# A change to a kernel

A Trainium2 kernel in Tile for eight cores. Each change is traced through the code before it is run; then its result is given, and at the end why.

## The inputs

From the reference program:

~~~python
kernel_name = 'mk_xattn_ffn_d1_seqx_r4_beda4d'
~~~

The reference program's inputs, by name, type and shape, before any split over the cores:

~~~text
x: bfloat16 [4, 512, 512]
ctx_1024: bfloat16 [4, 512, 256]
fside_BxSx2_0: bfloat16 [4, 512, 2]
L0_xattn_Wq: bfloat16 [512, 512]
L0_xattn_Wkv: bfloat16 [256, 1024]
L0_xattn_Wout: bfloat16 [512, 512]
L0_xattn_bout: bfloat16 [512]
L0_ffn_w1: bfloat16 [2048, 512]
L0_ffn_w2: bfloat16 [512, 2048]
L0_ffn_gamma: bfloat16 [512]
~~~

## The kernel

This version passes the check below.

~~~python
from contextlib import ExitStack
import ml_dtypes
import numpy as np
import concourse.bass as bass
import concourse.tile as tile
from concourse import mybir
from concourse.libnrt import PhysicalAddress, get_dma_mask_from_physical
F32 = mybir.dt.float32
F16 = mybir.dt.float16
BF = mybir.dt.bfloat16
ALU = mybir.AluOpType
ACT = mybir.ActivationFunctionType
AX = mybir.AxisListType
ENG = mybir.EngineType
MAGIC = 12582912.0
LIMIT = 240.0 * 240.0
GROUPS = [list(range(8))]
def input_shard_spec():
    b = ("core_a", "core_b")
    e = ("core_a", "core_b", "hbm")
    return {
        "x": (b, "hbm", None),
        "ctx_1024": (b, None, None),
        "fside_BxSx2_0": (b, None, None),
        "L0_ffn_w1": (e, None),
        "L0_ffn_w2": (None, e),
    }
def _consts():
    row = np.arange(128)
    bf = ml_dtypes.bfloat16
    f32c = np.zeros((128, 32), np.float32)
    f32c[:, 0:8] = np.tile(10000.0 ** (-np.arange(4) / 4.0) / (2 * np.pi), 2)[None, :]
    f32c[:, 8:12] = (row // 16 % 4)[:, None] == np.arange(4)[None, :]
    f32c[:, 12:20] = (row // 16)[:, None] == np.arange(8)[None, :]
    f32c[:, 20] = 1e-11
    sel = np.zeros((16, 2, 128), np.float32)
    d = row % 16
    sel[8 + d // 2, 0, row] = 1.0
    sel[d // 2, 1, row] = np.where(d % 2 == 0, -1.0, 1.0)
    return np.eye(128).astype(bf), f32c, sel.reshape(16, 256).astype(bf)
def kernel(tc, ins, outs):
    nc = tc.nc
    x, ctx, pos = ins["x"], ins["ctx_1024"], ins["fside_BxSx2_0"]
    Wq, Wkv, Wout = ins["L0_xattn_Wq"], ins["L0_xattn_Wkv"], ins["L0_xattn_Wout"]
    bout, w1, w2, gamma = ins["L0_xattn_bout"], ins["L0_ffn_w1"], ins["L0_ffn_w2"], ins["L0_ffn_gamma"]
    out = outs[0]
    identc, f32c, selc = _consts()
    seld = nc.inline_tensor(selc, name="selc")
    identd = nc.inline_tensor(identc, name="identc")
    f32d = nc.inline_tensor(f32c, name="f32c")
    V, P, S, T = nc.vector, nc.gpsimd, nc.scalar, nc.tensor
    with (
        tc.tile_pool(name="sb", bufs=1) as sb,
        tc.tile_pool(name="wk", bufs=2) as wk,
        tc.psum_pool(name="psq", bufs=2) as psq,
        tc.psum_pool(name="psu", bufs=1) as psu,
        tc.psum_pool(name="psm", bufs=1) as psm,
        ExitStack() as order_,
    ):
        every = {ENG.Activation, ENG.Pool, ENG.SP, ENG.DVE, ENG.PE}
        order_.enter_context(tc.manual_schedule(engines=every))
        def sbt(shape, dt, name):
            return sb.tile(shape, dt, name=name)
        once = {}
        def sb1(shape, dt, name):
            if name not in once:
                once[name] = sbt(shape, dt, name)
            return once[name]
        M = psm.tile([128, 512], F32, name="M")
        MK = [psm.tile([128, 512], F32, name=f"MK{i}") for i in range(2)]
        Ub = psu.tile([128, 512], F32, name="Ub")
        def mh(i, dt, n):
            return M[:, 256 * i : 256 * i + 256].bitcast(dt)[:, 0:n]
        ident = sbt([128, 128], BF, "ident")
        ident16 = sbt([128, 128], F16, "ident16")
        cst = sbt([128, 32], F32, "cst")
        sel = sbt([16, 256], BF, "sel")
        pos6 = sbt([128, 6, 2], BF, "pos6")
        xt = sbt([128, 2, 512], BF, "xt")
        ct = sbt([128, 4, 256], BF, "ct")
        wq = [sbt([128, 4, 256], BF, f"wq{i}") for i in range(2)]
        wk_ = [sbt([128, 2, 256], BF, f"wk_{i}") for i in range(2)]
        wv = sbt([128, 2, 512], BF, "wv")
        wo = sbt([128, 4, 512], BF, "wo")
        w1s = sbt([128, 2, 512], BF, "w1s")
        w2s = sbt([128, 4, 256], BF, "w2s")
        gam = sbt([128, 512], BF, "gam")
        bob = sbt([128, 512], BF, "bob")
        xb = sbt([128, 2, 512], BF, "xb")
        wkvv = Wkv.rearrange("(c p) f -> p c f", p=128)
        wqv = Wq.rearrange("(c p) f -> p c f", p=128)
        pid = S.partition_id()
        S.dma_start(out=pos6[:, 4:6, :], in_=pos[0, bass.ds((pid % 2) * 256, 256), :].rearrange("(p t) c -> p t c", t=2))
        D = nc.sync.dma_start
        D(out=xt[:], in_=x[0].rearrange("(p t) f -> p t f", t=2))
        D(out=cst[:], in_=f32d[:, :])
        D(out=pos6[:, 0:4, :], in_=pos[0].rearrange("(p t) c -> p t c", t=4))
        D(out=ct[:], in_=ctx[0].rearrange("(p t) f -> p t f", t=4))
        D(out=ident[:], in_=identd[:, :])
        D(out=sel[:], in_=seld[:, :])
        D(out=wk_[0][:], in_=wkvv[:, :, 0:256])
        D(out=wq[0][:], in_=wqv[:, :, 0:256])
        D(out=wv[:], in_=wkvv[:, :, 512:1024])
        D(out=wk_[1][:], in_=wkvv[:, :, 256:512])
        D(out=wq[1][:], in_=wqv[:, :, 256:512])
        D(out=w1s[:], in_=w1.rearrange("(c p) f -> p c f", p=128))
        D(out=w2s[:], in_=w2.rearrange("(c p) f -> p c f", p=128))
        D(out=wo[:], in_=Wout.rearrange("(c p) f -> p c f", p=128))
        D(out=bob[:], in_=bout[:].partition_broadcast(128))
        D(out=gam[:], in_=gamma[:].partition_broadcast(128))
        one = sbt([128, 1], F32, "one")
        blk = sbt([128, 8], BF, "blk")
        junk = sbt([128, 512], BF, "junk")
        vaug = sbt([128, 4, 32, 18], BF, "vaug")
        onesf = sbt([128, 128], F32, "onesf")
        maskb = sbt([128, 8, 128], BF, "maskb")
        warm = sbt([128, 512], BF, "warm")
        V.memset(warm[:], 0.0)
        V.memset(one[:], 0.0)
        V.memset(vaug[:, :, :, 16], 1.0)
        V.memset(onesf[:], 1.0)
        S.activation(junk[:, 0:1], one[:], ACT.Sin)
        for _ in range(8):
            T.matmul(Ub[:], lhsT=warm[:, 0:128], rhs=warm[:], start=True, stop=True)
        st = sbt([128, 2, 6], F32, "st")
        mv = sbt([128, 2, 2], F32, "mv")
        I32 = mybir.dt.int32
        def rsqrt_steps(y, hv, var, eps):
            tmp = sb1([128, 2], F32, "rsqrt")[:, 0 : y.free_size()]
            yield V.tensor_scalar(hv, var, eps, 0.5, ALU.add, ALU.mult)
            yield V.tensor_scalar(y.bitcast(I32), hv.bitcast(I32), -0.5, float(0x5F3759DF - 2**22), ALU.mult, ALU.add)
            for _ in range(2):
                yield V.tensor_tensor(tmp, y, y, ALU.mult)
                yield V.tensor_tensor(tmp, tmp, hv, ALU.mult)
                yield V.scalar_tensor_tensor(y, tmp, 1.5, y, ALU.subtract, ALU.mult)
        def rsqrt(*a):
            for _ in rsqrt_steps(*a):
                pass
        hv = sbt([128, 2], F32, "hv")
        ys = sbt([128, 2], F32, "ys")
        xc = sbt([128, 2, 512], BF, "xc")
        for t in range(2):
            V.bn_stats(st[:, t, :], xt[:, t, :])
        for t in range(2):
            V.bn_aggr(mv[:, t, :], st[:, t, :])
        turns = sbt([128, 6, 2, 8], F32, "turns")
        rnd = sbt([128, 96], F32, "rnd")
        tab = sbt([128, 6, 16], BF, "tab")
        V.tensor_tensor(turns[:, :, 0, :].rearrange("p t (c j) -> p t c j", c=2), pos6[:].unsqueeze(3).to_broadcast([128, 6, 2, 4]),
                        cst[:, 0:8].rearrange("p (c j) -> p c j", c=2).unsqueeze(1).to_broadcast([128, 6, 2, 4]), ALU.mult)
        V.tensor_scalar(turns[:, :, 1, :], turns[:, :, 0, :], 0.25, None, ALU.add)
        tf = turns[:].rearrange("p t s d -> p (t s d)")
        V.tensor_scalar(rnd[:], tf, MAGIC, MAGIC, ALU.add, ALU.subtract)
        V.tensor_tensor(rnd[:], tf, rnd[:], ALU.subtract)
        rstd = rsqrt_steps(ys[:], hv[:], mv[:, :, 1], 1e-5)
        wks = [sbt([128, 2, 128], BF, "wks0")]
        wqs = [sbt([128, 4, 128], BF, "wqs0")]
        def swap(dst, src, g0, g1):
            a, b = 128 * (g0 % 2), 128 * (g0 % 2) + 128 * (g1 - g0)
            for i in range(2):
                P.tensor_copy(dst[g0 // 2][:, :, a + i : b : 2], src[g0 // 2][:, :, a + 1 - i : b : 2])
        kTa = sbt([128, 4, 512], BF, "kTa")
        qTa = sbt([128, 4, 256], BF, "qTa")
        qma = sbt([128, 32, 256], BF, "qma")
        kT = [kTa[:, g, :] for g in range(4)]
        qT = [qTa[:, g, :] for g in range(4)]
        qm = [qma[:, 8 * g : 8 * g + 8, :] for g in range(4)]
        def mul(nm, g, p, tb, s, n):
            hold[nm, g, s] = wk.tile([128, n], BF, name=f"m{nm}{s}")
            V.tensor_tensor(hold[nm, g, s][:], p, tb[:, s, :], ALU.mult)
        def kp(g, s):
            w = (wk_, wks)[s][g // 2]
            for c in range(2):
                T.matmul(MK[s][:], lhsT=w[:, c, 128 * (g % 2) : 128 * (g % 2) + 128], rhs=cT[:, c, :], start=c == 0, stop=c == 1)
        def km(g, s):
            mul("k", g, MK[s][:], tabk, s, 512)
        def ka(g):
            V.tensor_tensor(kT[g], hold["k", g, 0][:], hold["k", g, 1][:], ALU.add)
        def qp(g, s):
            w = (wq, wqs)[s][g // 2]
            for c in range(4):
                T.matmul(M[:, 256 * s : 256 * s + 256], lhsT=w[:, c, 128 * (g % 2) : 128 * (g % 2) + 128], rhs=xT[:, c, :], start=c == 0, stop=c == 3)
        def qm_(g, s):
            mul("q", g, M[:, 256 * s : 256 * s + 256], tabq, s, 256)
        def qa(g):
            V.tensor_tensor(qT[g], hold["q", g, 0][:], hold["q", g, 1][:], ALU.add)
        def mask(g, t, h0=0, h1=8, E=V):
            E.tensor_tensor(qm[g][:, h0:h1, 128 * t : 128 * t + 128],
                            qT[g][:, 128 * t : 128 * t + 128].unsqueeze(1).to_broadcast([128, h1 - h0, 128]), maskb[:, h0:h1, :], ALU.mult)
        hold, vps = {}, {}
        pairs = [i ^ 1 for i in range(32)]
        def kpc(g, c):
            T.matmul(MK[0][:], lhsT=wk_[g // 2][:, c, 128 * (g % 2) : 128 * (g % 2) + 128], rhs=cT[:, c, :], start=c == 0, stop=c == 1)
        def qpc(g, c0, c1):
            for c in range(c0, c1):
                T.matmul(M[:, 0:256], lhsT=wq[g // 2][:, c, 128 * (g % 2) : 128 * (g % 2) + 128], rhs=xT[:, c, :], start=c == 0, stop=c == 3)
        def kmul(g, s):
            mul("k", g, MK[0][:], tabk, s, 512)
        def qmul(g, s):
            mul("q", g, M[:, 0:256], tabq, s, 256)
        def shuf(nm, g, n):
            hold[nm, g, 2] = wk.tile([128, n], BF, name=f"m{nm}2")
            V.stream_shuffle(hold[nm, g, 2][:], hold[nm, g, 1][:], pairs)
        def sub(nm, g, dst):
            V.tensor_tensor(dst[g], hold[nm, g, 0][:], hold[nm, g, 2][:], ALU.subtract)
        def vp(t, a):
            for c in range(2):
                T.matmul(a, lhsT=cT[:, c, 128 * t : 128 * t + 128], rhs=wv[:, c, :], start=c == 0, stop=c == 1)
            vps[t] = a
        def vev(t, E):
            E(vaug[:, t, :, 0:16], vps[t].rearrange("p (h d) -> p h d", d=16))
        Lt, Pt, U = {}, {}, {}
        order = [(0, 0), (1, 0), (0, 1), (1, 1), (0, 2), (0, 3), (1, 2), (1, 3)]
        steps = [(t, g, kt) for t, g in order for kt in range(4)]
        def qk(s):
            t, g, kt = steps[s]
            L = psq.tile([128, 2, 512], F32, name="L")
            for i in range(2):
                T.matmul(L[:, i, :], lhsT=kT[g][:, 128 * kt : 128 * kt + 128],
                         rhs=qm[g][:, 4 * i : 4 * i + 4, 128 * t : 128 * t + 128], start=True, stop=True)
            Lt[s] = L
        def ex(s):
            p = wk.tile([128, 8, 128], BF, name="Pt", bufs=3)
            S.activation(p[:].rearrange("p h q -> p (h q)"), Lt[s][:].rearrange("p a b -> p (a b)"), ACT.Exp, scale=0.25)
            Pt[s] = p
        def av(s):
            t, g, kt = steps[s]
            if kt == 0:
                U[t, g] = (MK[1], Ub)[s // 4 % 2][:, 0:136].rearrange("p (h d) -> p h d", d=17)
            for h in range(8):
                T.matmul(U[t, g][:, h, :], lhsT=Pt[s][:, h, :], rhs=vaug[:, kt, 8 * g + h, 0:17],
                         start=(kt == 0 and h == 0), stop=kt == 3, skip_group_check=True)
        an = sbt([128, 2, 512], BF, "an")
        aT = sbt([128, 4, 256], BF, "aT")
        def norm(t, g):
            u = U[t, g]
            rc = wk.tile([128, 8], F32, name="rc")
            V.reciprocal(rc[:], u[:, :, 16])
            V.tensor_tensor(an[:, t, 128 * g : 128 * g + 128].rearrange("p (h d) -> p h d", d=16), u[:, :, 0:16],
                            rc[:].unsqueeze(2).to_broadcast([128, 8, 16]), ALU.mult)
        def atr(t, g0, g1):
            if (t, g0) == (1, 3):
                pt = Ub[:, 272:336].bitcast(BF).rearrange("p (g q) -> p g q", g=1)
            else:
                pt = mh(1, BF, 128 * (g1 - g0)).rearrange("p (g q) -> p g q", q=128)
            for g in range(g0, g1):
                T.transpose(pt[:, g - g0, :], an[:, t, 128 * g : 128 * g + 128], ident[:])
            hold["a"] = pt
        def aev(t, g0, g1):
            V.tensor_copy(aT[:, g0:g1, 128 * t : 128 * t + 128], hold["a"])
        sqk = sbt([128, 4, 512], BF, "sqk")
        sqq = sbt([128, 4, 256], BF, "sqq")
        flag = sbt([1, 1], mybir.dt.int32, "flag")
        def sq(g):
            P.tensor_tensor(sqk[:, g, :], kT[g], kT[g], ALU.mult)
            P.tensor_tensor(sqq[:, g, :], qT[g], qT[g], ALU.mult)
        mx = sbt([128, 2], BF, "mx")
        mx2 = sbt([1, 2], F32, "mx2")
        def bound(i):
            if i == 0:
                for g in range(4):
                    for t in range(6):
                        src = sqk[:, g, 128 * t : 128 * t + 128] if t < 4 else sqq[:, g, 128 * (t - 4) : 128 * (t - 3)]
                        o = 32 * t + 8 * g
                        T.matmul(M[:, o : o + 8], lhsT=src, rhs=blk[:], start=True, stop=True)
            elif i == 1:
                V.tensor_reduce(mx[:, 0:1], M[:, 0:128], AX.X, ALU.max)
                V.tensor_reduce(mx[:, 1:2], M[:, 128:192], AX.X, ALU.max)
            elif i == 2:
                pt = mh(0, BF, 256)
                for j in range(2):
                    T.transpose(pt[0:1, 128 * j : 128 * j + 128], mx[:, j : j + 1], ident[:])
            else:
                V.tensor_reduce(mx2[:], mh(0, BF, 256)[0:1, :].rearrange("p (j q) -> p j q", j=2), AX.X, ALU.max)
                V.tensor_scalar(flag[:], mx2[:, 0:1], mx2[:, 1:2], LIMIT, ALU.mult, ALU.is_le)
        def with_max():
            fq = wk.tile([128, 256], BF, name="fq")
            fk = wk.tile([128, 512], BF, name="fk")
            fv = wk.tile([128, 4, 16], BF, name="fv")
            with tc.For_i(0, 32, 1) as h:
                V.tensor_copy(fq[:], qma[:, bass.ds(h, 1), :].rearrange("p o q -> p (o q)"))
                V.tensor_copy(fk[:], kTa[:, bass.ds(h // 8, 1), :].rearrange("p o k -> p (o k)"))
                V.tensor_copy(fv[:], vaug[:, :, bass.ds(h, 1), 0:16].rearrange("p k o d -> p k (o d)"))
                for t in range(2):
                    l = psq.tile([128, 512], F32, name="fl", tag="L")
                    T.matmul(l[:], lhsT=fq[:, 128 * t : 128 * t + 128], rhs=fk[:], start=True, stop=True)
                    nm = wk.tile([128, 1], F32, name="fnm")
                    sm = wk.tile([128, 1], F32, name="fsm")
                    rs = wk.tile([128, 1], F32, name="frs")
                    V.tensor_reduce(nm[:], l[:], AX.X, ALU.max)
                    V.tensor_scalar(nm[:], nm[:], -0.25, None, ALU.mult)
                    p = wk.tile([128, 512], BF, name="fp")
                    pT = wk.tile([128, 512], BF, name="fpT")
                    S.activation(p[:], l[:], ACT.Exp, bias=nm[:], scale=0.25, accum_out=sm[:])
                    pt = psq.tile([128, 512], BF, name="fpt", tag="L")
                    for k in range(4):
                        T.transpose(pt[:, 128 * k : 128 * k + 128], p[:, 128 * k : 128 * k + 128], ident[:])
                    V.tensor_copy(pT[:], pt[:])
                    u = M[:, 0:16]
                    for k in range(4):
                        T.matmul(u, lhsT=pT[:, 128 * k : 128 * k + 128], rhs=fv[:, k, :], start=k == 0, stop=k == 3)
                    V.reciprocal(rs[:], sm[:])
                    V.tensor_scalar(an[:, t, bass.ds(h * 16, 16)], u, rs[:], None, ALU.mult)
        W = {}
        ab = sbt([128, 2], F32, "ab")
        def wsum(i):
            w = (w1s if i == 0 else w2s)[:].rearrange("p a b -> p (a b)")
            V.tensor_reduce(ab[:, i : i + 1], w, AX.X, ALU.add, apply_absolute_value=True)
        def wgather():
            aball = sbt([128, 8, 2], F32, "aball")
            with tc.collective(replica_groups=GROUPS, shared_outs=[aball[:]], sems=1) as cc:
                (recv,) = cc.sems
                inc = cc.remote_dma_broadcast_einops(aball[:], ab[:], remote_sem=recv, repeat="R p f -> S p R f")
                cc.wait_inc(recv, inc, acquire=[aball[:]])
            W["aball"] = aball
        mean = sbt([128, 2], F32, "mean")
        mean127 = sbt([128, 2], F32, "mean127")
        sc = sbt([128, 2], F32, "sc")
        lim = sbt([128, 2, 2], F32, "lim")
        part = sbt([128, 2], F32, "part")
        def wpart():
            V.tensor_reduce(part[:], W["aball"][:].rearrange("p r f -> p f r"), AX.X, ALU.add)
        def wtot():
            T.matmul(M[:, 0:2], lhsT=onesf[:], rhs=part[:], start=True, stop=True)
        def wscale():
            V.tensor_scalar(mean[:], M[:, 0:2], 1.0 / (2048 * 512), 1e-5, ALU.mult, ALU.max)
            V.reciprocal(sc[:], mean[:])
            for j, f in enumerate((1.25, -1.25)):
                V.tensor_scalar(lim[:, j, :], mean[:], f, None, ALU.mult)
            V.tensor_scalar(mean127[:], mean[:], 1.0 / 127.0, None, ALU.mult)
        def wclip(i):
            w = (w1s if i == 0 else w2s)[:].rearrange("p a b -> p (a b)")
            W["c", i] = wk.tile([128, 1024], BF, name="wc")
            V.tensor_scalar(W["c", i][:], w, lim[:, 0, i : i + 1], lim[:, 1, i : i + 1], ALU.min, ALU.max)
        def wround(i):
            W["r", i] = wk.tile([128, 1024], F16, name="wr")
            V.tensor_scalar(W["r", i][:], W["c", i][:], sc[:, i : i + 1], 1536.0, ALU.mult, ALU.add)
            W["t", i] = sbt([128, 1024], BF, f"wt{i}")
        def wtr(i, h):
            pt = MK[0][:, 256 * h : 256 * h + 256].bitcast(F16)
            r = W["r", i]
            for j in range(4):
                if i == 0:
                    c, o = 2 * h + j // 2, j % 2
                    src = r[:, 512 * o + 128 * c : 512 * o + 128 * c + 128]
                else:
                    src = r[:, 256 * j + 128 * h : 256 * j + 128 * h + 128]
                T.transpose(pt[:, 128 * j : 128 * j + 128], src, ident16[:])
        def wev(i, h):
            pt = MK[0][:, 256 * h : 256 * h + 256].bitcast(F16)
            V.tensor_scalar(W["t", i][:, 512 * h : 512 * h + 512], pt, 1536.0, None, ALU.subtract)
        def wsend(i):
            ev = sbt([128, 8, 1024], BF, f"wt{i}all")
            with tc.collective(replica_groups=GROUPS, shared_outs=[ev[:]], sems=1) as cc:
                (recv,) = cc.sems
                inc = cc.remote_dma_broadcast_einops(ev[:], W["t", i][:], remote_sem=recv, repeat="R p f -> S p R f")
                cc.wait_inc(recv, inc, acquire=[ev[:]])
            W["all", i] = ev
        y2 = [sbt([128, 512], BF, f"y2{t}") for t in range(2)]
        F = {}
        def wouta(t):
            a = MK[t][:]
            T.matmul(a[:], lhsT=ident[:], rhs=xb[:, t, :], start=True, stop=False)
            F["y1p", t] = a
        def woutb(t, g):
            T.matmul(F["y1p", t][:], lhsT=aT[:, g, 128 * t : 128 * t + 128], rhs=wo[:, g, :], start=False, stop=g == 3 or (t, g) == (1, 2), skip_group_check=(t, g) == (1, 3))
        def ln2a(t):
            a = F["y1p", t]
            F["y1", t] = sb1([128, 512], F32, f"y1_{t}")
            s6 = sb1([128, 6], F32, f"s6{t}")
            m2 = sb1([128, 2], F32, f"m2v{t}")
            lv = sb1([128, 1], F32, f"lv{t}")
            sinv = sb1([128, 1], F32, f"sinv{t}")
            V.bn_stats(s6[:], a[:])
            V.bn_aggr(m2[:], s6[:])
            F["ln", t] = m2, lv, sinv
        def ln2s(t):
            m2, lv, sinv = F["ln", t]
            S.activation(lv[:], m2[:, 1:2], ACT.Ln, bias=cst[:, 20:21], scale=1.0 + 1e-6)
            S.activation(sinv[:], lv[:], ACT.Exp, scale=-0.5)
        def ln2g(t):
            a, m2 = F["y1p", t], F["ln", t][0]
            gz = sb1([128, 512], F32, f"gz{t}")
            am = sb1([128, 1], F32, f"am{t}")
            V.scalar_tensor_tensor(gz[:], a[:], m2[:, 0:1], gam[:], ALU.subtract, ALU.mult)
            V.tensor_reduce(am[:], gz[:], AX.X, ALU.max, apply_absolute_value=True)
            F["gz", t] = gz, am
        def ln2r(t):
            (gz, am), sinv = F["gz", t], F["ln", t][2]
            A = sb1([128, 1], F32, f"A{t}")
            rA = sb1([128, 1], F32, f"rA{t}")
            dq = sb1([128, 1], F32, f"dq{t}")
            V.tensor_scalar(A[:], am[:], sinv[:], 1e-5, ALU.mult, ALU.max)
            V.reciprocal(rA[:], A[:])
            V.scalar_tensor_tensor(rA[:], rA[:], 127.0, sinv[:], ALU.mult, ALU.mult)
            F["A", t] = A, rA, dq
        def ln2q(t):
            gz, (A, rA, dq) = F["gz", t][0], F["A", t]
            zq = sb1([128, 512], F16, f"zq{t}")
            V.tensor_scalar(zq[:], gz[:], rA[:], 1536.0, ALU.mult, ALU.add)
            V.tensor_scalar(dq[:], A[:], mean127[:, 0:1], None, ALU.mult)
            F["zq", t], F["dq", t] = zq, dq
        def y1keep(t):
            S.copy(F["y1", t][:], F["y1p", t])
        def ztr(t):
            F["zp", t] = mh(1, F16, 512).rearrange("p (c q) -> p c q", c=4)
            for c in range(4):
                T.transpose(F["zp", t][:, c, :], F["zq", t][:, 128 * c : 128 * c + 128], ident16[:])
        def zev(t):
            zT = sb1([128, 4, 128], BF, f"zT{t}")
            V.tensor_scalar(zT[:], F["zp", t], 1536.0, None, ALU.subtract)
            F["zT", t] = zT
            F["hh", t] = sb1([128, 2048], BF, f"hh{t}")
            F["hm", t] = sb1([128, 4], F32, f"hm{t}")
            F["hq", t] = sb1([128, 2048], F16, f"hq{t}")
            F["hT", t] = sb1([128, 16, 128], BF, f"hT{t}")
        def ffn1(t, b):
            w1v = W["all", 0][:].rearrange("p r (c o) -> p r c o", c=4)
            if b % 2 == 0:
                F["hp", t, b // 2] = psq.tile([128, 2, 512], F32, name="hp", tag="L")
            for c in range(4):
                T.matmul(F["hp", t, b // 2][:, b % 2, :], lhsT=F["zT", t][:, c, :], rhs=w1v[:, 2 * b : 2 * b + 2, c, :], start=c == 0, stop=c == 3)
        def hpiece(t, b):
            return F["hh", t][:, 512 * b : 512 * b + 512]
        def gelu(t, b):
            S.activation(hpiece(t, b), F["hp", t, b // 2][:, b % 2, :], ACT.Gelu, scale=F["dq", t][:])
        def hred(t, i):
            V.tensor_reduce(F["hm", t][:, i : i + 1], hpiece(t, i), AX.X, ALU.max, apply_absolute_value=True)
        def hscale(t):
            hm = F["hm", t]
            A2 = sbt([128, 1], F32, f"A2{t}")
            rA2 = sbt([128, 1], F32, f"rA2{t}")
            dq2 = sbt([128, 1], F32, f"dq2{t}")
            V.tensor_reduce(A2[:], hm[:], AX.X, ALU.max)
            V.tensor_scalar(A2[:], A2[:], 1.0 / 127.0, 1e-5 / 127.0, ALU.mult, ALU.max)
            V.reciprocal(rA2[:], A2[:])
            for b in range(4):
                V.tensor_scalar(F["hq", t][:, 512 * b : 512 * b + 512], hpiece(t, b), rA2[:], 1536.0, ALU.mult, ALU.add)
            V.tensor_scalar(dq2[:], A2[:], mean[:, 1:2], None, ALU.mult)
            F["dq2", t] = dq2
        def htr(t, j):
            pt = F["pth", t, j] = MK[j][:].bitcast(F16).rearrange("p (c q) -> p c q", q=128)
            for c in range(8):
                o = 128 * (8 * j + c)
                T.transpose(pt[:, c, :], F["hq", t][:, o : o + 128], ident16[:])
        def hev(t, j, c0=0, c1=8):
            src, dst = F["pth", t, j][:, c0:c1, :], F["hT", t][:, 8 * j + c0 : 8 * j + c1, :]
            if j == 0:
                S.activation(dst, src, ACT.Copy, bias=-1536.0)
            else:
                V.tensor_scalar(dst, src, 1536.0, None, ALU.subtract)
        def ffn2(acc, t, c0, c1, lo=0, hi=512):
            w2v = W["all", 1][:].rearrange("p r (c o) -> p r c o", c=2)
            for i in range(c0, c1):
                c = (i + 8) % 16
                T.matmul(acc, lhsT=F["hT", t][:, c, :], rhs=w2v[:, c // 2, c % 2, lo:hi], start=i == 0, stop=i == 15)
        def yout(acc, t, lo=0, hi=512):
            V.scalar_tensor_tensor(y2[t][:, lo:hi], acc, F["dq2", t][:], F["y1", t][:, lo:hi], ALU.mult, ALU.add)
        pieces = [(0, 0, 256), (0, 256, 512), (1, 0, 256), (1, 256, 512)]
        gall = [sbt([128, 8, hi - lo], BF, f"gall{i}") for i, (t, lo, hi) in enumerate(pieces)]
        def to_rank0(arm):
            base = arm.logical - arm.logical % 8
            pas = [p for p in map(PhysicalAddress.from_phys, range(arm.pa.phys // 8 * 8, arm.pa.phys // 8 * 8 + 8))]
            rank = {p.to_logical() - base: p for p in pas}
            return arm.logical % 8, rank, lambda r: get_dma_mask_from_physical(rank[r].phys, rank[0].phys)
        ov = out[:].flatten_outer_dims().rearrange("(r p t) f -> p r t f", r=8, t=2)
        def send(cc, i):
            t, lo, hi = pieces[i]
            whole, slot, src = gall[i][:], lambda r: gall[i][:, r, :], y2[t][:, lo:hi]
            for arm in tc.SwitchCoreId([ENG.Pool], n=128):
                me, rank, mask = to_rank0(arm)
                if me == 0:
                    cc.wait_entry_barrier(synchronizes=[whole])
                    cc.wait_inc(cc.sems[i], sum(mask(r).bit_count() for r in range(1, 8)), acquire=[whole])
                else:
                    cc.remote_dma(slot(me), src, remote_sem=cc.sems[i], pid=rank[0].pnc, routing_id=rank[0].rid, dma_engine_mask=mask(me))
        vc = V.tensor_copy
        P.tensor_copy(maskb[:], cst[:, 12:20].unsqueeze(2).to_broadcast([128, 8, 128]))
        swap(wks, wk_, 0, 1)
        swap(wqs, wq, 0, 1)
        P.tensor_copy(blk[:], cst[:, 12:20])
        P.tensor_copy(ident16[:], ident[:])
        for t in range(2):
            P.tensor_tensor(xb[:, t, :], xt[:, t, :], bob[:], ALU.add)
        cT = sbt([128, 2, 512], BF, "cT")
        xT = sbt([128, 4, 256], BF, "xT")
        tabT = sbt([16, 6, 128], BF, "tabT")
        tabk = sbt([128, 2, 512], BF, "tabk")
        tabq = sbt([128, 2, 256], BF, "tabq")
        tabr = sbt([128, 2, 16], BF, "tabr")
        ptk = psq.tile([128, 2, 512], F32, name="ptab", tag="L")
        pc = psq.tile([128, 2, 512], F32, name="ptc", tag="L")
        px = Ub[:].bitcast(BF).rearrange("p (t c q) -> p t c q", t=2, c=4)
        pcb = pc[:].bitcast(BF)
        ptt = M[:].bitcast(BF)[0:16, 0:768].rearrange("p (t k) -> p t k", t=6)
        ptq = pc[:, :, 256:512]
        S.activation(tab[:].rearrange("p t d -> p (t d)"), rnd[:], ACT.Sin, scale=2 * np.pi)
        for c in range(2):
            for t in range(4):
                T.transpose(pcb[:, c, 128 * t : 128 * t + 128], ct[:, t, 128 * c : 128 * c + 128], ident[:])
        for t in range(4):
            T.transpose(ptt[:, t, :], tab[:, t, :], ident[:])
        S.copy(tabT[:, 0:4, :], ptt[:, 0:4, :])
        for c in range(2):
            vc(cT[:, c, :], pcb[:, c, 0:512])
            next(rstd)
        for t in range(2):
            V.tensor_scalar(xc[:, t, :], xt[:, t, :], mv[:, t, 0:1], None, ALU.subtract)
            next(rstd)
        kp(0, 0)
        for s in range(2):
            T.matmul(ptk[:, s, :], lhsT=sel[:, 128 * s : 128 * s + 128], rhs=tabT[:, 0:4, :], start=True, stop=True)
        for s in range(2):
            S.copy(tabk[:, s, :], ptk[:, s, :])
        for t in range(2):
            for c in range(4):
                T.transpose(px[:, t, c, :], xc[:, t, 128 * c : 128 * c + 128], ident[:])
        for _ in rstd:
            pass
        for t in range(2):
            V.tensor_scalar(tabr[:, t, :], tab[:, 4 + t, :], ys[:, t : t + 1], None, ALU.mult)
        kp(0, 1)
        for t in range(2):
            T.transpose(ptt[:, 4 + t, :], tabr[:, t, :], ident[:])
        vc(xT[:, :, 0:128], px[:, 0])
        vc(xT[:, :, 128:256], px[:, 1])
        S.copy(tabT[:, 4:6, :], ptt[:, 4:6, :])
        va = psq.tile([128, 2, 512], F32, name="va", tag="L")
        vp(0, va[:, 0, :])
        km(0, 0)
        km(0, 1)
        for s in range(2):
            T.matmul(ptq[:, s, :], lhsT=sel[:, 128 * s : 128 * s + 128], rhs=tabT[:, 4:6, :], start=True, stop=True)
        qp(0, 0)
        qp(0, 1)
        vp(1, va[:, 1, :])
        S.copy(tabq[:], ptq)
        S.preload_act_table_set("natural_log_exp_and_others")
        ka(0)
        for s in range(2):
            qm_(0, s)
        qa(0)
        mask(0, 0, 0, 4)
        mask(0, 0, 4, 8)
        for t in range(2):
            vp(2 + t, MK[t][:])
            vev(t, S.copy)
        qk(0)
        qk(1)
        for t in range(2, 4):
            vev(t, S.copy)
        qpc(1, 0, 4)
        mask(0, 1)
        def chain(g, k, q, m0, m1, E):
            return [*((k + c, L(kpc, g, c)) for c in range(2)), (k + 2, L(kmul, g, 0)), (k + 2, L(kmul, g, 1)), (k + 3, L(shuf, "k", g, 512)), (k + 3, L(sub, "k", g, kT)),
                    (q, L(qpc, g, 0, 2)), (q + 1, L(qpc, g, 2, 4)), (q + 2, L(qmul, g, 0)), (q + 2, L(qmul, g, 1)), (q + 3, L(shuf, "q", g, 256)), (q + 3, L(sub, "q", g, qT)),
                    (m0, L(mask, g, 0)), (m1, L(mask, g, 1, 0, 8, E)), (m1, L(sq, g))]
        L = lambda f, *a: (lambda: f(*a))
        work = [
            (0, L(kpc, 1, 0)), (0, L(qmul, 1, 0)), (0, L(qmul, 1, 1)), (0, L(shuf, "q", 1, 256)), (0, L(sub, "q", 1, qT)),
            (1, L(kpc, 1, 1)), (1, L(kmul, 1, 0)), (1, L(kmul, 1, 1)), (2, L(shuf, "k", 1, 512)), (2, L(sub, "k", 1, kT)),
            (3, L(mask, 1, 0)), (4, L(sq, 0)), (4, L(sq, 1)),
            (3, L(wsum, 0)), (4, L(wsum, 1)), (4, wgather), (5, L(mask, 1, 1)), (5, L(norm, *order[0])),
            (9, L(norm, *order[1])),
            *chain(2, 4, 6, 9, 10, P),
            (13, L(norm, *order[2])), (17, L(norm, *order[3])),
            (12, wpart), (13, wtot), (13, wscale), (13, L(wclip, 0)), (14, L(wclip, 1)), (14, L(wround, 0)), (15, L(wround, 1)),
            *chain(3, 7, 10, 13, 17, P),
            (16, L(wtr, 0, 0)), (17, L(wtr, 0, 1)), (18, L(wev, 0, 0)), (18, L(wev, 0, 1)), (18, L(wsend, 0)),
            (19, L(wtr, 1, 0)), (20, L(wtr, 1, 1)), (21, L(wev, 1, 0)), (21, L(wev, 1, 1)), (21, L(wsend, 1)),
            *((s + s // 27, L(norm, *order[s // 4 - 1])) for s in range(20, 32, 4)),
            (24, L(bound, 0)), (25, L(bound, 1)), (26, L(bound, 2)), (27, L(bound, 3)),
            (21, L(atr, 0, 0, 3)), (21, L(aev, 0, 0, 3)), (22, L(wouta, 0)), (23, L(woutb, 0, 0)), (24, L(woutb, 0, 1)), (24, L(woutb, 0, 2)),
            (25, L(atr, 0, 3, 4)), (25, L(aev, 0, 3, 4)), (26, L(woutb, 0, 3)), (27, L(atr, 1, 0, 2)), (27, L(aev, 1, 0, 2)),
            (27, L(ln2a, 0)), (29, L(wouta, 1)), (28, L(ln2g, 0)), (29, L(woutb, 1, 0)), (29, L(atr, 1, 2, 3)), (30, L(aev, 1, 2, 3)),
            (30, L(woutb, 1, 1)), (31, L(woutb, 1, 2)), (31, L(ln2r, 0)),
        ]
        for s in range(32):
            if s == 31:
                ln2s(0)
            ex(s)
            if s + 2 < 32:
                qk(s + 2)
            av(s)
            for at, f in work:
                if at == s:
                    f()
        for g_ in gall:
            P.memset(g_[:], 0.0)
        norm(1, 3)
        ln2q(0)
        safe = nc.values_load(flag[:], min_val=0, max_val=1)
        with tc.If(safe == 0, preferred_fallthrough_block=False):
            with_max()
            for t in range(2):
                atr(t, 0, 3 + (t == 0))
                aev(t, 0, 3 + (t == 0))
                wouta(t)
                for g in range(3 + (t == 0)):
                    woutb(t, g)
            ln2a(0)
            ln2s(0)
            ln2g(0)
            ln2r(0)
            ln2q(0)
        y1keep(0)
        ztr(0)
        zev(0)
        with tc.collective(replica_groups=GROUPS, shared_outs=[g_[:] for g_ in gall], sems=4) as cc:
            atr(1, 3, 4)
            aev(1, 3, 4)
            woutb(1, 3)
            ln2a(1)
            ln2s(1)
            y1keep(1)
            S.activation(junk[:, 0:1], one[:], ACT.Gelu)
            for b in range(4):
                ffn1(0, b)
            for b in range(4):
                gelu(0, b)
            ln2g(1)
            ln2r(1)
            ln2q(1)
            ztr(1)
            hred(0, 0)
            zev(1)
            for b in range(1, 4):
                hred(0, b)
            hscale(0)
            for j in range(2):
                for b in range(2 * j, 2 * j + 2):
                    ffn1(1, b)
                for b in range(2 * j, 2 * j + 2):
                    gelu(1, b)
            for b in range(3):
                hred(1, b)
            for j in (1, 0):
                htr(0, j)
            hev(0, 1, 0, 4)
            hev(0, 1, 4, 8)
            hev(0, 0, 0, 4)
            hev(0, 0, 4, 8)
            hred(1, 3)
            hscale(1)
            ffn2(Ub[:], 0, 0, 16)
            yout(Ub[:], 0)
            send(cc, 0)
            send(cc, 1)
            for j in (1, 0):
                htr(1, j)
            hev(1, 1, 0, 4)
            hev(1, 1, 4, 8)
            hev(1, 0, 0, 4)
            hev(1, 0, 4, 8)
            acc = [M[:, 0:256], psq.tile([128, 256], F32, name="acc", tag="L")[:]]
            for h in range(2):
                ffn2(acc[h], 1, 0, 16, 256 * h, 256 * h + 256)
                yout(acc[h], 1, 256 * h, 256 * h + 256)
                send(cc, 2 + h)
        for i, (t, lo, hi) in enumerate(pieces):
            if lo == 0 and t == 0:
                D(out=ov[:, 0, 0], in_=y2[0][:])
            elif t == 1:
                D(out=ov[:, 0, 1, lo:hi], in_=y2[1][:, lo:hi])
            D(out=ov[:, 1:8, t, lo:hi], in_=gall[i][:, 1:8])
~~~

## The check

Each version is built for the chip and then run in the instruction-level simulator with its race detector on. The run must end, and the outputs must be finite and agree with the reference within bounds. A version can fail by a data race, a semaphore race, a deadlock, NaN or inf, wrong values, a read of memory that it has not written, or a refusal by the build. The simulator fills memory that was never written with NaN and refuses most reads of bytes that still belong to an earlier tile. Tile gives a tile its slot at its first write; tiles of one tag take their slots in the order in which the code first writes them, while other ready work may be reordered; a deadlock over slots is found when the kernel is built. The race detector takes semaphore waits and drains, with what follows from them, as order. Queue order serves between TensorE's matmuls and transposes, except in the row-tile case below; on another engine it does not order a compute instruction's write after an earlier compute instruction's read, whatever the distance. It also counts as data races, when nothing orders them, two engines on one PSUM bank and 32-partition quadrant, reads included; two matmuls from different row tiles of one tiling mode into one bank and quadrant; and two Pool instructions in which different Q7 cores both read or both write the same 16 partitions, the cores being counted from each operand's start partition. A wait on an engine's compute instruction covers its earlier compute instructions. Most reads of SBUF or PSUM bytes last written under another tensor's name are refused, padding included.

## Change 1, to the kernel above

~~~diff
--- before.py
+++ after.py
@@ -194,13 +194,20 @@
         def qpc(g, c0, c1):
             for c in range(c0, c1):
                 T.matmul(M[:, 0:256], lhsT=wq[g // 2][:, c, 128 * (g % 2) : 128 * (g % 2) + 128], rhs=xT[:, c, :], start=c == 0, stop=c == 3)
+        raw = {}
+        def kout(g):
+            raw["k", g] = wk.tile([128, 512], BF, name="kraw")
+            P.tensor_copy(raw["k", g][:], MK[0][:])
+        def qout(g):
+            raw["q", g] = wk.tile([128, 256], BF, name="qraw")
+            P.tensor_copy(raw["q", g][:], M[:, 0:256])
         def kmul(g, s):
-            mul("k", g, MK[0][:], tabk, s, 512)
+            mul("k", g, raw["k", g][:] if ("k", g) in raw else MK[0][:], tabk, s, 512)
         def qmul(g, s):
-            mul("q", g, M[:, 0:256], tabq, s, 256)
+            mul("q", g, raw["q", g][:] if ("q", g) in raw else M[:, 0:256], tabq, s, 256)
         def shuf(nm, g, n):
             hold[nm, g, 2] = wk.tile([128, n], BF, name=f"m{nm}2")
-            V.stream_shuffle(hold[nm, g, 2][:], hold[nm, g, 1][:], pairs)
+            V.stream_shuffle(hold[nm, g, 2][:].bitcast(I32), hold[nm, g, 1][:].bitcast(I32), pairs)
         def sub(nm, g, dst):
             V.tensor_tensor(dst[g], hold[nm, g, 0][:], hold[nm, g, 2][:], ALU.subtract)
         def vp(t, a):
@@ -551,29 +558,29 @@
             vev(t, S.copy)
         qpc(1, 0, 4)
         mask(0, 1)
-        def chain(g, k, q, m0, m1, E):
-            return [*((k + c, L(kpc, g, c)) for c in range(2)), (k + 2, L(kmul, g, 0)), (k + 2, L(kmul, g, 1)), (k + 3, L(shuf, "k", g, 512)), (k + 3, L(sub, "k", g, kT)),
-                    (q, L(qpc, g, 0, 2)), (q + 1, L(qpc, g, 2, 4)), (q + 2, L(qmul, g, 0)), (q + 2, L(qmul, g, 1)), (q + 3, L(shuf, "q", g, 256)), (q + 3, L(sub, "q", g, qT)),
-                    (m0, L(mask, g, 0)), (m1, L(mask, g, 1, 0, 8, E)), (m1, L(sq, g))]
+        def chain(g, k, q, m0, m1):
+            return [*((k + c, L(kpc, g, c)) for c in range(2)), (k + 1, L(kout, g)), (k + 2, L(kmul, g, 0)), (k + 2, L(kmul, g, 1)), (k + 3, L(shuf, "k", g, 512)), (k + 3, L(sub, "k", g, kT)),
+                    (q, L(qpc, g, 0, 2)), (q + 1, L(qpc, g, 2, 4)), (q + 1, L(qout, g)), (q + 2, L(qmul, g, 0)), (q + 2, L(qmul, g, 1)), (q + 3, L(shuf, "q", g, 256)), (q + 3, L(sub, "q", g, qT)),
+                    (m0, L(mask, g, 0)), (m1, L(mask, g, 1)), (m1 + 1, L(sq, g))]
         L = lambda f, *a: (lambda: f(*a))
         work = [
             (0, L(kpc, 1, 0)), (0, L(qmul, 1, 0)), (0, L(qmul, 1, 1)), (0, L(shuf, "q", 1, 256)), (0, L(sub, "q", 1, qT)),
             (1, L(kpc, 1, 1)), (1, L(kmul, 1, 0)), (1, L(kmul, 1, 1)), (2, L(shuf, "k", 1, 512)), (2, L(sub, "k", 1, kT)),
-            (3, L(mask, 1, 0)), (4, L(sq, 0)), (4, L(sq, 1)),
-            (3, L(wsum, 0)), (4, L(wsum, 1)), (4, wgather), (5, L(mask, 1, 1)), (5, L(norm, *order[0])),
-            (9, L(norm, *order[1])),
-            *chain(2, 4, 6, 9, 10, P),
+            (3, L(mask, 1, 0)),
+            *chain(2, 4, 6, 10, 16),
+            (3, L(wsum, 0)), (5, L(norm, *order[0])), (5, L(wsum, 1)), (5, wgather), (7, L(mask, 1, 1)),
+            (9, L(norm, *order[1])), (10, L(sq, 0)),
             (13, L(norm, *order[2])), (17, L(norm, *order[3])),
-            (12, wpart), (13, wtot), (13, wscale), (13, L(wclip, 0)), (14, L(wclip, 1)), (14, L(wround, 0)), (15, L(wround, 1)),
-            *chain(3, 7, 10, 13, 17, P),
-            (16, L(wtr, 0, 0)), (17, L(wtr, 0, 1)), (18, L(wev, 0, 0)), (18, L(wev, 0, 1)), (18, L(wsend, 0)),
-            (19, L(wtr, 1, 0)), (20, L(wtr, 1, 1)), (21, L(wev, 1, 0)), (21, L(wev, 1, 1)), (21, L(wsend, 1)),
-            *((s + s // 27, L(norm, *order[s // 4 - 1])) for s in range(20, 32, 4)),
+            (12, wpart), (13, wtot), (13, wscale), (14, L(wclip, 0)), (14, L(wclip, 1)), (15, L(wround, 0)), (15, L(wround, 1)),
+            *chain(3, 8, 10, 13, 19), (13, L(sq, 1)),
+            (17, L(wtr, 0, 0)), (18, L(wtr, 0, 1)), (18, L(wev, 0, 0)), (18, L(wev, 0, 1)), (18, L(wsend, 0)),
+            (19, L(wtr, 1, 0)), (20, L(wtr, 1, 1)), (20, L(wev, 1, 0)), (20, L(wev, 1, 1)), (20, L(wsend, 1)),
+            *((s, L(norm, *order[s // 4 - 1])) for s in range(20, 32, 4)),
             (24, L(bound, 0)), (25, L(bound, 1)), (26, L(bound, 2)), (27, L(bound, 3)),
             (21, L(atr, 0, 0, 3)), (21, L(aev, 0, 0, 3)), (22, L(wouta, 0)), (23, L(woutb, 0, 0)), (24, L(woutb, 0, 1)), (24, L(woutb, 0, 2)),
             (25, L(atr, 0, 3, 4)), (25, L(aev, 0, 3, 4)), (26, L(woutb, 0, 3)), (27, L(atr, 1, 0, 2)), (27, L(aev, 1, 0, 2)),
-            (27, L(ln2a, 0)), (29, L(wouta, 1)), (28, L(ln2g, 0)), (29, L(woutb, 1, 0)), (29, L(atr, 1, 2, 3)), (30, L(aev, 1, 2, 3)),
-            (30, L(woutb, 1, 1)), (31, L(woutb, 1, 2)), (31, L(ln2r, 0)),
+            (27, L(ln2a, 0)), (30, L(wouta, 1)), (28, L(ln2g, 0)), (30, L(woutb, 1, 0)), (29, L(atr, 1, 2, 3)), (30, L(aev, 1, 2, 3)),
+            (31, L(woutb, 1, 1)), (31, L(woutb, 1, 2)), (31, L(ln2r, 0)),
         ]
         for s in range(32):
             if s == 31:
~~~

### Trace

1. The diff, hunk by hunk.
 - Hunk 1a adds `raw`, `kout` and `qout`. `kout` writes a new `wk` tile "kraw" [128,512] BF from `MK[0]`; `qout` writes "qraw" [128,256] BF from `M[:, 0:256]`. Both use `P.tensor_copy`.
 - Hunk 1b makes `kmul` and `qmul` take `raw[...]` as their operand when the key exists, and otherwise PSUM as before.
 - Hunk 1c has `shuf` view source and destination as I32.
 - Hunk 2a gives `chain` the entries `(k + 1, L(kout, g))` and `(q + 1, L(qout, g))`, drops `E`, and moves `sq` to `m1 + 1`.
 - Hunk 2b moves `work` entries: `chain(2, 4, 6, 10, 16)`, `chain(3, 8, 10, 13, 19)`, the `sq`, `mask`, `wsum`, `wgather`, `wclip`, `wround`, `wtr`, `wev`, `wsend` and `norm` steps, and `wouta(1)` with its followers.

2. Operands of `kout`. The names resolve as `V, P, S, T = nc.vector, nc.gpsimd, nc.scalar, nc.tensor`, so `P` is GpSimd. The source is `MK[0][:]`, with `MK = [psm.tile([128, 512], F32, name=f"MK{i}") for i in range(2)]`, and `psm` comes from `tc.psum_pool(name="psm", bufs=1)`. The source is therefore a whole PSUM bank. Is this operand legal for that engine? The Trainium skill's PSUM page says GpSimd can neither read nor write PSUM, and that a GpSimd operation with a PSUM operand fails the back end's verifier. The engine is named explicitly as `nc.gpsimd`, not `nc.any`, so no engine picker stands between the line and that rule. This is a finding against `kout`.

3. Is `kout` reached? `work` holds `*chain(2, 4, 6, 10, 16)`, whose entry is `(4 + 1, L(kout, 2))`. The Python loop `for s in range(32)` calls `f()` where `at == s`, so s = 5 runs `kout(2)`. The loop is unrolled at build time, with no runtime condition around it. For g = 3 the entry is (9, kout(3)). Both copies are emitted on every build.

4. `qout` has the same form: `P.tensor_copy(raw["q", g][:], M[:, 0:256])` with `M = psm.tile(...)`. It is emitted at s = 7 for g = 2 and at s = 11 for g = 3. That makes four offending instructions in all.

5. Did the earlier code ever give `P` a PSUM source? `swap` reads `wk_`/`wq` in SBUF; `sq` reads `kT`, `qT`; `maskb` and `blk` come from `cst`; `ident16` from `ident`; `xb` from `xt` and `bob`; `mask(..., E=P)` read `qT` and `maskb`. All of these are SBUF, so the new copies are the first PSUM reads on this engine.

6. `kmul` with raw: does the tile exist before its read? For g = 2, `kout` runs at 5 and `kmul(2,0)` and `kmul(2,1)` at 6. For g = 1, ("k",1) is not in `raw`, so `MK[0][:]` is used as before. "kraw" has two slots for g = 2 and g = 3, so there is no slot cycle. The tags add 2·1024 + 2·512 = 3072 bytes per partition. The lookup is sound in itself.

7. `shuf` as I32: `hold` tiles are [128,512] or [128,256] BF, so the views are [128,256] or [128,128] in 4-byte words, and `pairs` permutes partitions only. Two adjacent BF elements share a partition, and moving them together gives the same bytes if the words move unchanged. The Trainium skill says the engine's compute converts integers through fp32 outside raw-bit mode; whether the shuffle is a raw move the printed lines do not settle. Any effect would come only after a successful build.

8. Moved k chain and `MK[0]`. For g = 2, `kpc` is at 4 and 5, and the copy at 5. For g = 3, `kpc` is at 8 and 9, the copy at 9, `kmul` at 10, and `sub` at 11. `wtr(0,0)` first writes `MK[0]` at 17. `wev(0,·)` comes at 18 after `wtr(0,1)`; `wtr(1,0)` at 19, `wtr(1,1)` at 20, then `wev(1,·)` at 20, later in the list. `wouta(0)` takes `MK[0]` at 22. No value is overwritten before its read.

9. Moved q chain and `M`. For g = 3, `qpc` is at 10 and 11 and `qout` at 11. `wtot` writes `M[:, 0:2]` at 13, followed by `wscale`. `bound(0)` starts at 24. The sequence holds.

10. Masks against `qk(s + 2)`. The group (0,2) starts at step 16, issued at s = 14; its mask is at 10, after `sub` for q at 9. The group (1,1) starts at step 12, issued at s = 10; its mask is at 7. The group (0,3) starts at 20, issued at 18; its mask is at 13, after `sub` at 13 in list order. (1,2) has its mask at 16 and is issued at 22; (1,3) has its mask at 19 and is issued at 26. Every consumer follows its producer.

11. `sq` and `norm`. `sq(2)` is at 17 and `sq(3)` at 20, both before `bound(0)` at 24. `norm(1,2)` is now at 28, after `av(27)`; `atr(1,2,3)` is at 29 and `wouta(1)`, which overwrites `MK[1]`, at 30. `av(28)` to `av(31)` use `Ub`, because 28 // 4 % 2 = 1. The old accumulator is read before it is replaced.

12. Does another failure come earlier? No slot cycle showed in steps 6 to 11, and races or wrong values need a finished build. The PSUM source on GpSimd is certain, on every schedule and for all four copies. The forecast is that the build refuses the kernel on `P.tensor_copy(raw["k", g][:], MK[0][:])`, or on its q counterpart.

Verdict before the run: the build refuses it (chance of passing: 2 in 100).

### Result

The version was refused by the build.

~~~text
ValueError: I-426 (InstTensorCopy): ins[0], tensor 'MK0_112', is in PSUM, which the Pool engine (nc.gpsimd) cannot read or write, and the compiler refuses it. Issue this instruction on nc.vector or nc.scalar, or give it a tensor in SBUF
~~~

## Trying a fix

Step 2 found this fault and step 3 its reach: `ins[0]` of the InstTensorCopy, `MK0_112`, is `MK[0]`, the PSUM source of `kout` on Pool. Step 4's `qout` reads `M` the same way. Both need an engine with a PSUM port; ScalarE leaves VectorE's share as planned.

~~~diff
--- before.py
+++ after.py
@@ -198,8 +198,8 @@
         def kout(g):
             raw["k", g] = wk.tile([128, 512], BF, name="kraw")
-            P.tensor_copy(raw["k", g][:], MK[0][:])
+            S.copy(raw["k", g][:], MK[0][:])
         def qout(g):
             raw["q", g] = wk.tile([128, 256], BF, name="qraw")
-            P.tensor_copy(raw["q", g][:], M[:, 0:256])
+            S.copy(raw["q", g][:], M[:, 0:256])
         def kmul(g, s):
             mul("k", g, raw["k", g][:] if ("k", g) in raw else MK[0][:], tabk, s, 512)
~~~

ScalarE may read PSUM, and `S.copy` already does so into BF tiles, so all four copies become legal. They stand after the last `kpc` or `qpc` and before the products, and Tile adds the waits. The new tags add 3072 bytes per partition, which a rough total still fits below 208 KiB. What remains is the I32 view in `shuf`, if the shuffle converts words instead of moving them, and one more BF rounding of k and q. Chance of passing: 84 in 100.

The patched version passed the check.

The pass confirms that the four copies are legal on ScalarE and that the kept schedule, the I32 views in `shuf` and the extra rounding stay within the check; no part was tested alone, and the patched version was not run on a chip. The patch cures the fault. It gives up running the copies on Pool beside ScalarE's work: they now share ScalarE's queue with the `ex(s)` activations.

## Why change 1 failed

The rule that decides is that Pool can neither read nor write PSUM. The Trainium skill's PSUM page states it, and the message repeats it.

Before the change, `kmul` and `qmul` read the PSUM banks through `V.tensor_tensor`, and every `P` copy or product took SBUF operands. ScalarE may read PSUM, so `S.copy` keeps the new SBUF copies. The moved masks play no part in this refusal.

On a chip. The build refuses this version, so no program exists and nothing reaches a chip.

The trace in hindsight. Step 2 decided it: the engine named in the call was set against the pool that holds the source tile. Step 3, that the call is emitted on every build, and step 4, which counted four such copies, hold as well. Step 7 left open whether `stream_shuffle` on `I32` views moves the words unchanged; the patched version keeps those views and passed, which shows for the simulator only that the results stay within bounds. The schedule of steps 8 to 11 ran in the patched version, with the copies on ScalarE, and no fault showed.

To carry over. When a change moves work onto `nc.gpsimd`, look up the pool of each operand tile: a source or destination in PSUM is refused, while a copy's read of PSUM on the Vector or Scalar engine is allowed.
